# A change to a kernel

A Trainium2 kernel in raw Bass. Each change is traced through the code before it is run; then its result is given, and at the end why.

## The kernel

This version passes the check below. Parts that the changes do not touch are left out, as marked.

~~~python
from contextlib import ExitStack
import numpy as np
import concourse.bass as bass
from concourse import mybir
F32 = mybir.dt.float32
U32 = mybir.dt.uint32
BF16 = mybir.dt.bfloat16
ALU = mybir.AluOpType
ACT = mybir.ActivationFunctionType
AX = mybir.AxisListType.X
B, S, H = 16, 256, 128
L = S - 2
T = B * L
W2 = 2 * L
NT = B // 2
C = L // 2
BN = H // 2
E = 8
# ... lines 19 to 22 left out
NH, D = 8, 64
# ... lines 24 to 26 left out
WIDE = 4
WHOLE = 32
PARTS = (0, 64, 96)
class Kit:
    def __init__(self, nc, ins, out):
        self.nc, self.ins, self.out = nc, ins, out
        self.norms = 0
        self.to_load, self.lasting = [], []
    def semaphore(self, phase, name):
        if self.phase is not phase:
            self.phase, mine = phase, []
            self.phase_semaphores = mine
            phase.callback(self.end_phase, mine)
        self.phase_semaphores.append(self.nc.alloc_semaphore(name))
        return self.phase_semaphores[-1]
    def ahead(self, ctx, tag, tiles):
        semaphore = self.nc.alloc_semaphore(f"{tag}_loaded")
# ... lines 44 to 48 left out
    def load_ahead(self, sp):
        for tile, source, semaphore in self.to_load:
            sp.dma_start(tile[tuple(slice(None) for _ in tile.shape)], self.ins[source]).then_inc(semaphore, 16)
        self.to_load = []
# ... lines 53 to 56 left out
LN_STAGES = ("centred", "squares", "var", "log", "scale", "scaled")
# ... lines 58 to 63 left out
    for count in counts:
        if not isinstance(count, int):
            engine.to_reg(count)
def cols(t, width):
    return bass.ds(t * width, width)
def token_mixer(k):
    nc = k.nc
    N = 2 * S
    with ExitStack() as ctx:
        def sb(name, shape):
            return ctx.enter_context(nc.sbuf_tensor(name, shape, F32))
        def sem(name):
            return k.semaphore(ctx, name)
# ... lines 77 to 84 left out
        lanes = range(WIDE)
# ... lines 86 to 88 left out
        squares = [sb(f"squares{u}", [H, N]) for u in lanes]
        scale = [sb(f"scale{u}", [H, N]) for u in lanes]
        normed = [sb(f"normed{u}", [H, N]) for u in lanes]
        second = [sb(f"second{u}", [H, N]) for u in lanes]
        pairmax = [sb(f"pairmax{u}", [H, 2, S - 1]) for u in lanes]
        acc = [[ctx.enter_context(nc.psum_tensor(f"tok_p{u}_{n}", [128, 512], F32)) for n in range(2)]
               for u in lanes]
        loaded, x_loaded, pad_zero = sem("tok_loaded"), sem("x_loaded"), sem("pad_zero")
# ... lines 97 to 100 left out
        ln = [{n: sem(f"tok_ln{j}_{n}") for n in LN_STAGES}
              for j in range(3)]
        block = ctx.enter_context(nc.Block())
        @block.sync
        def _(sp):
            w = k.ins
            for dst, src in ((w_compress[:, :], w["w_compress"]), (w_main[:, :, :], w["w_main"]),
                             (w_expand[:, :], w["w_expand"]), (w_up[:, :], w["tok_up"]),
                             (w_down[:, :], w["tok_down"]), (vec[:, :], w["tok_vec"])):
                sp.dma_start(dst, src).then_inc(loaded, 16)
            for n in range(4):
                sp.dma_start(x[:, n * B * S // 4:(n + 1) * B * S // 4],
                             w["x"][:, n * B * S // 4:(n + 1) * B * S // 4]).then_inc(x_loaded, 16)
# ... lines 114 to 147 left out
        def _(act):
            act.wait_ge(loaded, 16 * 6)
            for step in range(NT // WIDE):
                i = step * WIDE
                for u in lanes:
                    act.wait_ge(s["compressed"], i + u + 1)
                    act.activation(squeezed[u][:, :, 1:S + 1],
                                   acc[u][0][0:BN, :].rearrange("p (b s) -> p b s", b=2),
                                   ACT.Silu, bias=b_compress).then_inc(s["squeezed"], 1)
                for u in lanes:
                    act.wait_ge(s["convolved"], i + u + 1)
                    act.activation(mixed[u][:, :], acc[u][1][0:BN, :], ACT.Silu,
                                   bias=b_main).then_inc(s["mixed"], 1)
                norm_act(act, k, ln[0], i, squares, scale, acc, 1, 0)
                for u in lanes:
                    act.wait_ge(s["up"], i + u + 1)
                    act.activation(mixed[u][:, :], acc[u][1][0:BN, :], ACT.Gelu,
                                   bias=b_up).then_inc(s["gelu"], 1)
                norm_act(act, k, ln[1], i, squares, scale, acc, 1, 0)
                norm_act(act, k, ln[2], i, squares, scale, acc, 1, 0, W2)
        @block.vector
        def _(dve):
# ... lines 170 to 172 left out
            dve.wait_ge(loaded, 16 * 6)
            dve.wait_ge(x_loaded, 16 * 4)
            for step in range(NT // WIDE):
# ... lines 176 to 182 left out
                for u in lanes:
                    dve.wait_ge(ln[0]["scaled"], i + u + 1)
                    dve.tensor_scalar(normed[u][:, :], normed[u][:, :], g1, b1, ALU.mult, ALU.add)\
                        .then_inc(s["norm1"], 1)
                for u in lanes:
                    dve.wait_ge(s["down"], i + u + 1)
                    dve.wait_ge(s["norm1"], i + u + 1)
                    dve.scalar_tensor_tensor(second[u][:, :], acc[u][0][:, :], b_down, normed[u][:, :],
                                             ALU.add, ALU.add).then_inc(s["summed2"], 1)
                norm_dve(dve, ln[1], i, scale, acc, 1, second)
                for u in lanes:
                    dve.wait_ge(ln[1]["scaled"], i + u + 1)
                    dve.tensor_scalar(second[u][:, :], second[u][:, :], g2, b2, ALU.mult, ALU.add)\
                        .then_inc(s["affine2"], 1)
                for u in lanes:
                    y = second[u][:, :].rearrange("p (b s) -> p b s", b=2)
# ... lines 199 to 201 left out
                for u in lanes:
                    dve.wait_ge(s["pairmax"], i + u + 1)
                    dve.tensor_tensor(k.h[:, cols(i + u, W2)].rearrange("p (b s) -> p b s", b=2),
                                      pairmax[u][:, :, 0:L], pairmax[u][:, :, 1:L + 1], ALU.max)\
                        .then_inc(s["pooled"], 1)
                norm_dve(dve, ln[2], i, scale, acc, 1, [k.xn[:, cols(i + u, W2)] for u in lanes], W2)
def norm_pe(pe, k, ln, i, source, ready, squares, acc, at, var, n=512):
    for u in range(len(squares)):
        if ready is not None:
            pe.wait_ge(ready, i + u + 1)
        src = source[u] if n != 512 else source[u][:, 0:n]
        pe.matmul(acc[u][at][:, 0:n], k.centre, src, start=True, stop=True).then_inc(ln["centred"], 1)
    for u in range(len(squares)):
        pe.wait_ge(ln["squares"], i + u + 1)
        pe.matmul(acc[u][var][:, 0:n], k.average, squares[u][:, 0:n],
                  start=True, stop=True).then_inc(ln["var"], 1)
def norm_act(act, k, ln, i, squares, scale, acc, at, var, n=512):
    load_exp_ln(act)
    for u in range(len(squares)):
        act.wait_ge(ln["centred"], i + u + 1)
        act.activation(squares[u][:, 0:n], acc[u][at][:, 0:n], ACT.Square).then_inc(ln["squares"], 1)
    for u in range(len(squares)):
        act.wait_ge(ln["var"], i + u + 1)
        act.activation(scale[u][:, 0:n], acc[u][var][:, 0:n], ACT.Ln, bias=k.eps)\
            .then_inc(ln["log"], 1)
    for u in range(len(squares)):
        act.wait_ge(ln["log"], i + u + 1)
        act.activation(scale[u][:, 0:n], scale[u][:, 0:n], ACT.Exp, scale=-0.5)\
            .then_inc(ln["scale"], 1)
def norm_dve(dve, ln, i, scale, acc, at, out, n=512):
    for u in range(len(out)):
        dve.wait_ge(ln["scale"], i + u + 1)
        dst = out[u] if n != 512 else out[u][:, 0:n]
        dve.tensor_tensor(dst, acc[u][at][:, 0:n], scale[u][:, 0:n], ALU.mult).then_inc(ln["scaled"], 1)
def setup(k):
    nc = k.nc
    with ExitStack() as ctx:
        loaded = k.semaphore(ctx, "const_loaded")
        block = ctx.enter_context(nc.Block())
        @block.sync
        def _(sp):
            sp.dma_start(k.const[:, :], k.ins["const"]).then_inc(loaded, 16)
        @block.vector
# ... lines 245 to 289 stand in the diff
        first, second = sb("first", [C, NC, 1]), sb("second", [C, NC, 1])
        total = sb("total", [C, NC, 1])
# ... lines 292 to 330 stand in the diff
            def link(ins):
                nonlocal count
# ... lines 333 to 396 stand in the diff
    dve.tensor_tensor(rest[64:128], source[64:128], parts[64:128], ALU.subtract).then_inc(done, 1)
    dve.wait_ge(done, before + 2)
    dve.tensor_copy(parts[64:128], rest[64:128]).then_inc(done, 1)
    dve.wait_ge(done, before + 3)
    dve.tensor_tensor(parts[96:128], rest[96:128], parts[96:128], ALU.subtract).then_inc(done, 1)
    dve.wait_ge(done, before + 4)
def attention0(k):
    with ExitStack() as ctx:
        xm = ctx.enter_context(k.nc.sbuf_tensor("xm", [H, B, L + 3], F32))
        tiles = k.ahead(ctx, "ma", {
            "w_in": ([H, 2, H], "in_proj_x"), "w_z": ([H, 2, H], "in_proj_z"),
            "w_bc": ([H, 2, 128], "x_proj_bc"), "w_dtr": ([H, 2, DR], "x_proj_dt"),
            "w_dt": ([DR + 1, 2, H], "dt_proj"), "w_out": ([H, 2, H], "out_proj"),
            "vec": ([H, 2, 2], "mamba_vec"),
            "conv": ([H, 2, 4], "conv_w"), "a": ([H, 2, DS], "a_log")})
        external_attention(k, xm)
        mamba(k, xm, *tiles)
def external_attention(k, xm):
    nc = k.nc
    with ExitStack() as ctx:
        def sb(name, shape, dt=F32):
            return ctx.enter_context(nc.sbuf_tensor(f"ea_{name}", shape, dt))
        def sem(name):
            return k.semaphore(ctx, f"ea_{name}")
        lanes = range(WIDE)
# ... lines 422 to 426 left out
        total = [sb(f"total{u}", [C, 4, 1]) for u in lanes]
        turned = [sb(f"turned{u}", [128, W2]) for u in lanes]
        squares = [sb(f"squares{u}", [H, W2]) for u in lanes]
        scale = [sb(f"scale{u}", [H, W2]) for u in lanes]
        normed = [sb(f"normed{u}", [H, W2]) for u in lanes]
        acc = [[ctx.enter_context(nc.psum_tensor(f"ea_p{u}_{n}", [128, 512], F32)) for n in range(2)]
               for u in lanes]
        loaded, prepared = sem("loaded"), sem("prepared")
        s = {n: sem(n) for n in ("copied", "logits", "top", "shifted", "exps", "total", "recip",
                                 "probs", "turned", "kept", "affine", "gelu", "xm")}
        ln = {n: sem("ln_" + n) for n in LN_STAGES}
        block = ctx.enter_context(nc.Block())
        @block.sync
        def _(sp):
            for dst, src in ((mk, "mk"), (mv, "mv"), (vec, "ea_vec")):
                sp.dma_start(dst[:, :], k.ins[src]).then_inc(loaded, 16)
            k.load_ahead(sp)
        @block.gpsimd
        def _(pool):
            for step in range(NT // WIDE):
                i = step * WIDE
                for u in lanes:
                    pool.wait_ge(s["logits"], i)
                    pool.tensor_copy(xs[u][:, :], k.xn[:, cols(i + u, W2)]).then_inc(s["copied"], 1)
        @block.tensor
        def _(pe):
            pe.wait_ge(loaded, 48)
            pe.matmul(acc[0][0][:, 0:H], mv[:, :], k.centre, start=True, stop=True).then_inc(prepared, 1)
            pe.wait_ge(prepared, 2)
            for step in range(NT // WIDE):
                i = step * WIDE
                pe.wait_ge(s["xm"], i)
                for u in lanes:
# ... lines 460 to 463 left out
                    mm.then_inc(s["logits"], 1)
                for u in lanes:
# ... lines 466 to 469 left out
                    mm.then_inc(s["turned"], 1)
# ... lines 471 to 479 left out
        def _(act):
            for step in range(NT // WIDE):
                i = step * WIDE
                load_exp_ln(act)
                for u in lanes:
                    act.wait_ge(s["shifted"], i + u + 1)
                    act.activation(probs[u][:, :, :], probs[u][:, :, :], ACT.Exp).then_inc(s["exps"], 1)
                for u in lanes:
                    act.wait_ge(s["turned"], i + u + 1)
                    act.activation(turned[u][:, :], acc[u][1][:, 0:W2], ACT.Copy).then_inc(s["kept"], 1)
                norm_act(act, k, ln, i, squares, scale, acc, 0, 1, W2)
                for u in lanes:
                    act.wait_ge(s["affine"], i + u + 1)
                    act.activation(normed[u][:, :], normed[u][:, :], ACT.Gelu).then_inc(s["gelu"], 1)
        @block.vector
        def _(dve):
# ... lines 496 to 499 left out
            for step in range(NT // WIDE):
                i = step * WIDE
                over = lambda t: t[:, :, 0:1].to_broadcast([C, 4, 128])
                rows = lambda u: acc[u][0][0:C, :].rearrange("p (c s) -> p c s", c=4)
# ... lines 504 to 531 left out
def mamba(k, xm, weights, loaded):
    nc = k.nc
    HV = range(2)
    with ExitStack() as ctx:
        def sb(name, shape, dt=F32):
            return ctx.enter_context(nc.sbuf_tensor(f"ma_{name}", shape, dt))
        def sem(name):
            return k.semaphore(ctx, f"ma_{name}")
# ... lines 540 to 556 left out
        psum = lambda n: ctx.enter_context(nc.psum_tensor(f"ma_ps_{n}", [128, 512], F32))
# ... lines 558 to 573 left out
        block = ctx.enter_context(nc.Block())
# ... lines 575 to 580 left out
        NPOOL = 2 * len(POOLED)
# ... lines 582 to 807 left out
        def _(pool):
            pool.wait_ge(pads, N_PADS)
            def tile(t, u, before, more):
                done = t * NS
                for n in range(DS):
# ... lines 813 to 825 left out
                    if n + 2 in POOLED:
                        pool.wait_ge(s["c_kept"], t * N_SPREAD + place_of_b(n + 2) + 1)
                        pool.wait_ge(s["dtx"], 2 * (t + 1))
                        kept = b_kept[(t * NPOOL + pooled_of(n + 2)) // 2 % 2]
# ... lines 830 to 835 left out
        def _(dve):
# ... lines 837 to 843 left out
            for h in HV:
                for tap in range(4):
                    dve.tensor_scalar(scaled_in[:, h, tap, :], w_in[:, h, :], conv[:, h, tap:tap + 1],
                                      None, ALU.mult).then_inc(scaled_w, 1)
            for h in HV:
                dve.tensor_scalar(skip_d[:, h, :], k.ident, vec[:, h, 1:2], None, ALU.mult).then_inc(skips, 1)
            dve.wait_ge(a_exp, 1)
            dve.tensor_scalar(a[:, :, :], a[:, :, :], -1.0, None, ALU.mult).then_inc(a_ready, 1)
# ... lines 852 to 859 left out
            def steps_of_time(t, q):
# ... lines 861 to 864 left out
                for h in HV:
                    dve.wait_ge(s["dt"], 2 * t + h + 1)
                    dve.tensor_tensor(dtx[q][h][:, :], dt[q][h][:, :], xact[q][h][:, :], ALU.mult)\
# ... lines 868 to 872 left out
            def gated(t, q):
                dve.wait_ge(s["y_add"], (t + 1) * NS)
                dve.wait_ge(s["gate"], 2 * t + 2)
                for h in HV:
                    dve.tensor_tensor(y[h][:, :], y_sum[h][:, 0:W2], gate[q][h][:, :], ALU.mult)\
                        .then_inc(s["y"], 1)
            def add(t):
                dve.wait_ge(s["out"], t + 1)
                dve.tensor_tensor(k.h[:, cols(t, W2)], p[0][:, 0:W2], k.h[:, cols(t, W2)], ALU.add)\
                    .then_inc(s["added"], 1)
            def tile(t, u, before, more):
                steps = ahead(t + 1, 1 - u) if more else {}
                if before:
                    steps |= {0: lambda: gated(t - 1, 1 - u), 3: lambda: add(t - 1)}
                done = t * NS
                dve.wait_ge(s["dtx"], 2 * (t + 1))
                def driven_by(n, h):
                    if n not in POOLED:
# ... lines 891 to 893 left out
                        dve.tensor_tensor(dbx[h][:, :, 1:L + 1], two(b_all[:, 0:W2]), two(dtx[u][h][:, :]),
                                          ALU.mult).then_inc(s["dbx"], 1)
                def scanned(n, h):
# ... lines 897 to 903 left out
                    dve.wait_ge(s["da"], done + m + 1)
                    dve.wait_ge(s["hc"], max(done + m - 3, 0))
                    dve.tensor_tensor_scan(line(state[m % 4][:, :, :]), line(decay), line(driven),
                                           0.0, ALU.mult, ALU.add).then_inc(s["scan"], 1)
                for n in range(DS):
                    for h in HV:
                        driven_by(n, h)
                    for h in HV:
                        scanned(n, h)
                    if n in steps:
                        steps[n]()
            run(dve, tile)
            gated(NT - 1, (NT - 1) % 2)
            add(NT - 1)
def experts0(k):
    with ExitStack() as weights:
        routing = k.ahead(weights, "route0", {"w": ([H, E], "router_w"), "b": ([C, E], "router_b")})
# ... lines 921 to 928 stand in the diff
    with ExitStack() as ctx:
        def sb(name, shape, dt=F32):
            return ctx.enter_context(nc.sbuf_tensor(f"ex0_{name}", shape, dt))
        def sem(name):
            return k.semaphore(ctx, f"ex0_{name}")
        gate_up, down, down_bias, bias = weights
        gate_scaled, up_one = sb("gate_scaled", [H, E, 2]), sb("up_one", [H, E, 2])
        sig = [sb(f"sig{n}", [H, W2]) for n in range(2)]
        gelu = [sb(f"gelu{n}", [H, W2]) for n in range(2)]
        inner = [sb(f"inner{n}", [H, W2]) for n in range(2)]
        weighted = [sb(f"weighted{n}", [H, W2]) for n in range(2)]
        psum = lambda n: ctx.enter_context(nc.psum_tensor(f"ex0_{n}", [128, 512], F32))
        gate, up = [psum("gate0"), psum("gate1")], [psum("up0"), psum("up1")]
        weight, total = [psum("weight0"), psum("weight1")], psum("total")
        ready = sem("ready")
        s = {n: sem(n) for n in ("gated", "upped", "spread", "sig", "gelu", "inner", "weighted",
                                 "downed", "added")}
        block = ctx.enter_context(nc.Block())
        halves = [(e, j) for e in range(E) for j in range(2)]
        NHF = len(halves)
        @block.tensor
        def _(pe):
            pe.wait_ge(loaded, 64)
            for t in range(NT):
                done = t * NHF
                x = k.xn[:, cols(t, W2)]
# ... lines 955 to 959 left out
                for n, (e, j) in enumerate(halves):
# ... lines 961 to 970 left out
                    if j == 0:
                        if n >= 4:
                            pe.wait_ge(s["weighted"], done + n - 2)
                        pe.matmul(weight[e % 2][:, 0:W2], k.select[:, e:e + 1].to_broadcast([128, 128]),
                                  k.wt_parts[:, cols(t, W2)], start=True, stop=True)\
                            .then_inc(s["spread"], 1)
                    if n == 0:
                        pe.wait_ge(s["added"], t)
                        pe.matmul(total[:, 0:W2], down_bias[:, :], k.wt[:, cols(t, W2)],
# ... lines 980 to 984 left out
        def _(act):
            act.wait_ge(ready, 2)
            for t in range(NT):
                done = t * NHF
                for n, (e, j) in enumerate(halves):
                    act.wait_ge(s["gated"], done + n + 1)
                    if n >= 2:
                        act.wait_ge(s["gelu"], done + n - 1)
                    act.activation(sig[j][:, :], gate[j][:, 0:W2], ACT.Sigmoid,
                                   bias=gate_scaled[:, e, j:j + 1], scale=1.702).then_inc(s["sig"], 1)
        @block.vector
        def _(dve):
            dve.wait_ge(loaded, 64)
            dve.tensor_scalar(gate_scaled[:, :, :], bias[:, :, 0:2], 1.702, None, ALU.mult)\
                .then_inc(ready, 1)
            dve.tensor_scalar(up_one[:, :, :], bias[:, :, 2:4], 1.0, None, ALU.add).then_inc(ready, 1)
# ... lines 1001 to 1035 left out
def input_projection(k, weights, loaded):
    nc = k.nc
    with ExitStack() as ctx:
        def sb(name, shape, dt=F32):
            return ctx.enter_context(nc.sbuf_tensor(f"ip_{name}", shape, dt))
        def sem(name):
            return k.semaphore(ctx, f"ip_{name}")
        w, vec = weights
        two = lambda name: [sb(f"{name}{u}", [H, W2]) for u in range(2)]
        squares, scale, normed = two("squares"), two("scale"), two("normed")
        last_squares, last_scale = two("last_squares"), two("last_scale")
        bank = [ctx.enter_context(nc.psum_tensor(f"ip_p{n}", [128, 512], F32))[:, 0:W2] for n in range(8)]
# ... lines 1048 to 1053 left out
        xn = lambda t: k.xn[:, t * W2:(t + 1) * W2]
        block = ctx.enter_context(nc.Block())
# ... lines 1056 to 1059 left out
        def _(sp):
            k.load_ahead(sp)
        @block.tensor
        def _(pe):
            def step(first, middle, last):
# ... lines 1065 to 1095 left out
        def _(act):
            load_exp_ln(act)
            def step(first, middle, last):
# ... lines 1099 to 1125 left out
        def _(dve):
            dve.wait_ge(loaded, 32)
            def step(first, middle, last):
# ... lines 1129 to 1147 left out
def feed_forward(k, weights, loaded):
    nc = k.nc
    NB = FF // H
    with ExitStack() as ctx:
        def sb(name, shape, dt=F32):
            return ctx.enter_context(nc.sbuf_tensor(f"ff_{name}", shape, dt))
        def sem(name):
            return k.semaphore(ctx, f"ff_{name}")
        w1, w2, vec = weights
        two = lambda name: [sb(f"{name}{u}", [H, W2]) for u in range(2)]
        squares, scale, normed = two("squares"), two("scale"), two("normed")
        last_squares, last_scale = two("last_squares"), two("last_scale")
        hidden = [[sb(f"hidden{u}{n}", [H, W2]) for n in range(NB)] for u in range(2)]
        bank = [ctx.enter_context(nc.psum_tensor(f"ff_p{n}", [128, 512], F32))[:, 0:W2] for n in range(8)]
# ... lines 1162 to 1166 left out
        xn = lambda t: k.xn[:, t * W2:(t + 1) * W2]
        block = ctx.enter_context(nc.Block())
# ... lines 1169 to 1172 left out
        def _(sp):
            k.load_ahead(sp)
        @block.tensor
        def _(pe):
# ... lines 1177 to 1184 left out
            def step(first, middle, down, last):
# ... lines 1186 to 1219 left out
        def _(act):
# ... lines 1221 to 1228 left out
            def step(first, middle, down, last):
# ... lines 1230 to 1262 left out
        def _(dve):
            dve.wait_ge(loaded, 48)
            def step(first, middle, down, last):
# ... lines 1266 to 1287 left out
def fast_weights(k, layer, weights, loaded, n_loaded):
# ... lines 1289 to 1294 left out
    with ExitStack() as ctx:
        def sb(name, shape, dt=F32):
            return ctx.enter_context(nc.sbuf_tensor(f"{tag}_{name}", shape, dt))
        def sem(name):
            return k.semaphore(ctx, f"{tag}_{name}")
# ... lines 1300 to 1304 left out
        both = lambda name, shape: [per(f"{name}{parity}_", shape) for parity in range(2)]
        top = {n: per("top_" + n, [C, NH, 1]) for n in "kq"}
        total = {n: per("total_" + n, [C, NH, 1]) for n in "kq"}
# ... lines 1308 to 1331 left out
        bank = ctx.enter_context(nc.psum_tensor(f"{tag}_p", [128, 8, 512], F32))
# ... lines 1333 to 1341 left out
        BELOW, CORNER = 2, 1
# ... lines 1343 to 1357 left out
        block = ctx.enter_context(nc.Block())
# ... lines 1359 to 1440 left out
        def _(pe):
# ... lines 1442 to 1445 left out
            def stage(b, par, prepares, inverts, substitutes):
# ... lines 1447 to 1452 left out
                def project(name, u, bk, free, count):
                    if not prepares:
                        return
                    at, n = {"k": (NH * D, NH * D), "q": (0, NH * D), "beta": (3 * NH * D, NH)}[name]
# ... lines 1457 to 1669 left out
        def _(act):
            load_exp_ln(act)
            def stage(b, par, prepares, inverts, substitutes):
# ... lines 1673 to 1677 left out
                def turned(name, u, bk, dst):
# ... lines 1679 to 1722 left out
                if substitutes:
                    act.wait_ge(s["below_sum"], batches)
                    for g in (0, 2):
                        ins = act.activation(below[rows_of(g + 1)], blocks(bank[rows_of(g + 1), BELOW, :]), ACT.Copy)
# ... lines 1727 to 1755 left out
        def _(dve):
            dve.wait_ge(loaded, n_loaded)
            dve.wait_ge(cleared, 1)
            wide = lambda ap: ap.to_broadcast([C, NH, D])
            def stage(b, par, prepares, inverts, substitutes):
                c = b * 2
                bank_of = {"k": PROJ_K, "q": PROJ_Q}
                rows = {"k": k_rows, "q": q_rows}
# ... lines 1764 to 1795 left out
                def rest(u):
                    if substitutes:
                        at = rhs[u][half(1)]
# ... lines 1799 to 1874 left out
                if prepares:
                    dve.wait_ge(s["beta_exp"], b + 1)
                    dve.tensor_scalar(beta[:, :, :, :], beta[:, :, :, :], 1.0, None, ALU.add)\
# ... lines 1878 to 1881 left out
                if prepares:
                    dve.wait_ge(s["beta_one"], b + 1)
                    dve.reciprocal(beta[:, :, :, :], beta[:, :, :, :]).then_inc(s["beta"], 1)
# ... lines 1885 to 1915 left out
                mask_qk(1, 0)
                mask_qk(1, 1)
            stages(dve, stage)
            stage(B + 2, 0, False, False, False)
            if layer == 1:
                dve.wait_ge(s["added"], B)
                dve.tensor_tensor(k.h[:, :], k.h[:, :], k.r[:, :], ALU.add)
MASK_COLS = 128 + 16 * 32
def delta_masks():
    m = np.zeros((128, MASK_COLS), np.float32)
    m[:, 0:128] = np.arange(128)[:, None] <= np.arange(128)[None, :]
    for odd in range(2):
        m[64 * odd:64 * odd + 64, 128:] = np.eye(32, dtype=np.float32)[odd::2].reshape(-1)
    return m
def experts1(k):
    with ExitStack() as weights:
        (gate_w,), gate_loaded = k.ahead(weights, "route1", {"w": ([H, E], "gate_w")})
# ... lines 1933 to 1940 stand in the diff
    with ExitStack() as ctx:
        def sb(name, shape, dt=F32):
            return ctx.enter_context(nc.sbuf_tensor(f"ex1_{name}", shape, dt))
        def sem(name):
            return k.semaphore(ctx, f"ex1_{name}")
        w1, w2, sw1, sw2, b2, vec = weights
        relu = [sb(f"relu{n}", [H, W2]) for n in range(2)]
        weighted = [sb(f"weighted{n}", [H, W2]) for n in range(2)]
        shared = sb("shared", [H, W2])
        psum = lambda n: ctx.enter_context(nc.psum_tensor(f"ex1_{n}", [128, 512], F32))
        hidden, weight = [psum("hidden0"), psum("hidden1")], [psum("weight0"), psum("weight1")]
        hidden_shared, total = psum("hidden_shared"), psum("total")
        s = {n: sem(n) for n in ("hidden", "spread", "relu", "weighted", "summed", "shared_in",
                                 "shared", "total", "added")}
        block = ctx.enter_context(nc.Block())
        @block.tensor
        def _(pe):
            pe.wait_ge(loaded, 16 * 6)
            for t in range(NT):
                done = t * E
                x = k.xn[:, cols(t, W2)]
                def second(e):
# ... lines 1963 to 1968 left out
                for e in range(E):
# ... lines 1970 to 1976 left out
                    pe.matmul(weight[e % 2][:, 0:W2], k.select[:, e:e + 1].to_broadcast([128, 128]),
                              k.wt_parts[:, cols(t, W2)], start=True, stop=True).then_inc(s["spread"], 1)
                    if e == 0:
                        pe.wait_ge(s["added"], t)
                        pe.matmul(total[:, 0:W2], b2[:, :], k.wt[:, cols(t, W2)], start=True, stop=False)
                    else:
                        second(e - 1)
                second(E - 1)
# ... lines 1985 to 1988 left out
        def _(act):
            act.wait_ge(loaded, 16 * 6)
            for t in range(NT):
                done = t * E
                act.wait_ge(s["shared_in"], t + 1)
                act.wait_ge(s["total"], t)
                act.activation(shared[:, :], hidden_shared[:, 0:W2], ACT.Relu, bias=vec[:, E:E + 1])\
                    .then_inc(s["shared"], 1)
                for e in range(E):
                    act.wait_ge(s["hidden"], done + e + 1)
                    if e >= 2:
                        act.wait_ge(s["weighted"], done + e - 1)
                    act.activation(relu[e % 2][:, :], hidden[e % 2][:, 0:W2], ACT.Relu,
                                   bias=vec[:, e:e + 1]).then_inc(s["relu"], 1)
        @block.vector
        def _(dve):
            dve.wait_ge(loaded, 16 * 6)
            for t in range(NT):
                done = t * E
                for e in range(E):
                    dve.wait_ge(s["relu"], done + e + 1)
                    dve.wait_ge(s["spread"], done + e + 1)
                    if e >= 2:
                        dve.wait_ge(s["summed"], done + e - 1)
                    dve.tensor_tensor(weighted[e % 2][:, :], relu[e % 2][:, :], weight[e % 2][:, 0:W2],
                                      ALU.mult).then_inc(s["weighted"], 1)
                dve.wait_ge(s["total"], t + 1)
                dve.scalar_tensor_tensor(k.h[:, cols(t, W2)], total[:, 0:W2], vec[:, E + 1:E + 2],
                                         k.h[:, cols(t, W2)], ALU.add, ALU.add).then_inc(s["added"], 1)
# ... lines 2018 to 2021 left out
        block = ctx.enter_context(nc.Block())
        @block.sync
        def _(sp):
            sp.dma_start(k.out, k.h[:, :]).then_inc(stored, 16)
            sp.wait_ge(stored, 16)
PHASES = [setup, token_mixer, attention0, experts0, attention1, experts1, store]
def build(nc, ins, out, phases=None):
    k = Kit(nc, ins, out)
    with ExitStack() as ctx:
        k.h = ctx.enter_context(nc.sbuf_tensor("h", [H, T], F32))
        k.xn = ctx.enter_context(nc.sbuf_tensor("xn", [H, T], F32))
        k.wt = ctx.enter_context(nc.sbuf_tensor("wt", [E, T], F32))
        k.wt_parts = ctx.enter_context(nc.sbuf_tensor("wt_parts", [128, T], BF16))
        k.select = ctx.enter_context(nc.sbuf_tensor("select", [128, 32], BF16))
        k.const = ctx.enter_context(nc.sbuf_tensor("const", [128, CONST_COLS], F32))
        k.ident = k.const[:, 0:128]
        k.centre = k.const[:, 128:256]
        k.average = k.const[:, 256:384]
        k.eps = k.const[:, 384:385]
# ... lines 2041 to 2043 left out
CONST_COLS = 385 + 32 + 8
# ... lines 2045 to 2083 left out
    for at in PARTS:
# ... lines 2085 to 2116 left out
def kernel(**inputs):
# ... lines 2118 to 2121 left out
    ins = {n: nc.dram_tensor(f"in_{n}", a.shape, mybir.dt.from_np(a.dtype), kind="ExternalInput").ap()
# ... lines 2123 to 2127 left out
~~~

## The check

Each version is built for the chip and then run in the instruction-level simulator with its race detector on. The run must end, and the outputs must be finite and agree with the reference within bounds. A version can fail by a data race, a semaphore race, a deadlock, NaN or inf, wrong values, a read of memory that it has not written, or a refusal by the build. The simulator fills memory that was never written with NaN and refuses most reads of bytes that still belong to an earlier tile.

## Change 1, to the kernel above

~~~diff
--- before.py
+++ after.py
@@ -245,45 +245,21 @@
         def _(dve):
             dve.wait_ge(loaded, 16)
             dve.tensor_copy(k.select[:, :], k.const[:, 385:417])
-def block_norm(k):
-    nc = k.nc
-    name = f"norm{k.norms}"
-    k.norms += 1
-    with ExitStack() as ctx:
-        lanes = range(WIDE)
-        squares = [ctx.enter_context(nc.sbuf_tensor(f"{name}_sq{u}", [H, W2], F32)) for u in lanes]
-        scale = [ctx.enter_context(nc.sbuf_tensor(f"{name}_scale{u}", [H, W2], F32)) for u in lanes]
-        acc = [[ctx.enter_context(nc.psum_tensor(f"{name}_p{u}_{n}", [128, 512], F32)) for n in range(2)]
-               for u in lanes]
-        ln = {n: k.semaphore(ctx, f"{name}_{n}") for n in LN_STAGES}
-        block = ctx.enter_context(nc.Block())
-        @block.sync
-        def _(sp):
-            k.load_ahead(sp)
-        @block.tensor
-        def _(pe):
-            for step in range(NT // WIDE):
-                i = step * WIDE
-                pe.wait_ge(ln["scaled"], i)
-                norm_pe(pe, k, ln, i, [k.h[:, cols(i + u, W2)] for u in lanes], None, squares, acc,
-                        0, 1, W2)
-        @block.scalar
-        def _(act):
-            for step in range(NT // WIDE):
-                norm_act(act, k, ln, step * WIDE, squares, scale, acc, 0, 1, W2)
-        @block.vector
-        def _(dve):
-            for step in range(NT // WIDE):
-                i = step * WIDE
-                norm_dve(dve, ln, i, scale, acc, 0, [k.xn[:, cols(i + u, W2)] for u in lanes], W2)
-def router(k, tag, w, b, loaded, scores):
+def norm_and_route(k, tag, w, b, loaded, scores):
     nc = k.nc
     NC = T // C
+    PER = W2 // C
+    PART = NT // 2
+    RING = 3
     with ExitStack() as ctx:
         def sb(name, shape, dt=F32):
             return ctx.enter_context(nc.sbuf_tensor(f"{tag}_{name}", shape, dt))
         def sem(name):
             return k.semaphore(ctx, f"{tag}_{name}")
+        def psum(name):
+            return ctx.enter_context(nc.psum_tensor(f"{tag}_{name}", [128, 512], F32))
+        squares = [sb(f"sq{n}", [H, W2]) for n in range(RING)]
+        scale = [sb(f"scale{n}", [H, W2]) for n in range(RING)]
         logits, ex = sb("logits", [C, NC, E]), sb("ex", [C, NC, E])
         best, where = sb("best", [C, NC, E]), sb("where", [C, NC, E], U32)
         index = sb("index", [C, NC, E])
@@ -292,39 +268,86 @@
         hot = sb("hot", [C, NC, E])
         wide = sb("wide", [C, NC, 128])
         whole, parted = sb("whole", [C, NC, E]), sb("parted", [C, NC, E], BF16)
-        raw = ctx.enter_context(nc.psum_tensor(f"{tag}_raw", [128, 512], F32))
-        turned = [ctx.enter_context(nc.psum_tensor(f"{tag}_turned{n}", [128, 512], F32)) for n in range(4)]
-        projected, chain = sem("projected"), sem("chain")
-        shifted, exped, spread, turned_done = sem("shifted"), sem("exped"), sem("spread"), sem("turned")
-        kept = sem("kept")
+        centre = [psum(f"centre{n}") for n in range(RING)]
+        var = [psum(f"var{n}") for n in range(2)]
+        raw = [psum(f"raw{n}") for n in range(2)]
+        turned = centre
+        centred, squared, var_done, logged, scaled, normed = (sem(n) for n in (
+            "centred", "squared", "var_done", "logged", "scaled", "normed"))
+        projected, chain, shifted, exped, spread = (sem(n) for n in (
+            "projected", "chain", "shifted", "exped", "spread"))
+        turned_done, kept_parts, kept_whole = sem("turned_done"), sem("kept_parts"), sem("kept_whole")
         block = ctx.enter_context(nc.Block())
         n_loaded = 32 if b is not None else 16
+        part_of = lambda p: slice(p * PART * PER, (p + 1) * PART * PER)
+        @block.sync
+        def _(sp):
+            k.load_ahead(sp)
         @block.tensor
         def _(pe):
-            pe.wait_ge(loaded, n_loaded)
-            for c in range(NC):
-                mm = pe.matmul(raw[0:C, c * E:(c + 1) * E], k.xn[:, c * C:(c + 1) * C], w[:, :],
-                               start=True, stop=True)
-            mm.then_inc(projected, 1)
-            pe.wait_ge(spread, 1)
+            for t in range(NT + 3):
+                if t < NT:
+                    if t >= RING:
+                        pe.wait_ge(normed, t - RING + 1)
+                    pe.matmul(centre[t % RING][:, 0:W2], k.centre, k.h[:, cols(t, W2)],
+                              start=True, stop=True).then_inc(centred, 1)
+                if 0 <= t - 1 < NT:
+                    pe.wait_ge(squared, t)
+                    if t - 1 >= 2:
+                        pe.wait_ge(logged, t - 2)
+                    pe.matmul(var[(t - 1) % 2][:, 0:W2], k.average, squares[(t - 1) % RING][:, :],
+                              start=True, stop=True).then_inc(var_done, 1)
+                if t >= 3:
+                    if t == 3:
+                        pe.wait_ge(loaded, n_loaded)
+                    pe.wait_ge(normed, t - 2)
+                    for c in range((t - 3) * PER, (t - 2) * PER):
+                        mm = pe.matmul(raw[(t - 3) // PART][0:C, c * E:(c + 1) * E], k.xn[:, c * C:(c + 1) * C], w[:, :],
+                                       start=True, stop=True)
+                    mm.then_inc(projected, 1)
             for t in range(NT):
-                if t >= 4:
-                    pe.wait_ge(kept, 2 * (t - 3))
-                for c in range(4):
-                    mm = pe.transpose(turned[t % 4][:, c * C:(c + 1) * C], wide[:, 4 * t + c, :],
+                pe.wait_ge(spread, t // PART + 1)
+                if t >= RING:
+                    pe.wait_ge(kept_parts, t - RING + 1)
+                    pe.wait_ge(kept_whole, t - RING + 1)
+                for c in range(PER):
+                    mm = pe.transpose(turned[t % RING][:, c * C:(c + 1) * C], wide[:, PER * t + c, :],
                                       k.ident[0:C, 0:C])
                 mm.then_inc(turned_done, 1)
         @block.scalar
         def _(act):
             load_exp_ln(act)
-            act.wait_ge(shifted, 1)
-            act.activation(ex[:, :, :], ex[:, :, :], ACT.Exp).then_inc(exped, 1)
+            def softmax(p):
+                act.wait_ge(shifted, p + 1)
+                act.activation(ex[:, part_of(p), :], ex[:, part_of(p), :], ACT.Exp).then_inc(exped, 1)
+            for t in range(NT + 1):
+                if t < NT:
+                    act.wait_ge(centred, t + 1)
+                    if t >= RING:
+                        act.wait_ge(var_done, t - RING + 1)
+                    act.activation(squares[t % RING][:, :], centre[t % RING][:, 0:W2], ACT.Square)\
+                        .then_inc(squared, 1)
+                if t >= 1:
+                    u = t - 1
+                    act.wait_ge(var_done, u + 1)
+                    if u >= RING:
+                        act.wait_ge(normed, u - RING + 1)
+                    act.activation(scale[u % RING][:, :], var[u % 2][:, 0:W2], ACT.Ln, bias=k.eps)\
+                        .then_inc(logged, 1)
+                    act.wait_ge(logged, u + 1)
+                    act.activation(scale[u % RING][:, :], scale[u % RING][:, :], ACT.Exp, scale=-0.5)\
+                        .then_inc(scaled, 1)
+                if t == NT - 1:
+                    softmax(0)
             for t in range(NT):
+                if t == PART:
+                    softmax(1)
                 act.wait_ge(turned_done, t + 1)
                 at = slice(t * W2, (t + 1) * W2)
-                act.activation(k.wt[:, at], turned[t % 4][WHOLE:WHOLE + E, 0:W2], ACT.Copy)\
-                    .then_inc(kept, 1)
-                act.activation(k.wt_parts[:, at], turned[t % 4][:, 0:W2], ACT.Copy).then_inc(kept, 1)
+                if t < PART:
+                    act.activation(k.wt[:, at], turned[t % RING][WHOLE:WHOLE + E, 0:W2], ACT.Copy)\
+                        .then_inc(kept_whole, 1)
+                act.activation(k.wt_parts[:, at], turned[t % RING][:, 0:W2], ACT.Copy).then_inc(kept_parts, 1)
         @block.vector
         def _(dve):
             count = 0
@@ -333,64 +356,97 @@
                 count += 1
                 ins.then_inc(chain, 1)
                 dve.wait_ge(chain, count)
+            def norm(t):
+                dve.wait_ge(scaled, t + 1)
+                dve.tensor_tensor(k.xn[:, cols(t, W2)], centre[t % RING][:, 0:W2], scale[t % RING][:, :],
+                                  ALU.mult).then_inc(normed, 1)
             def over(t, n=E):
-                return t.to_broadcast([C, NC, n])
-            dve.memset(wide[:, :, :], 0.0).then_inc(chain, 1)
-            count += 1
+                return t.to_broadcast([C, PART * PER, n])
+            iota = k.const[0:C, 417:425].rearrange("p (a e) -> p a e", a=1)
+            def take(p):
+                m = part_of(p)
+                dve.wait_ge(projected, (p + 1) * PART)
+                rows = raw[p][0:C, m.start * E:m.stop * E].rearrange("p (c e) -> p c e", e=E)
+                if b is not None:
+                    link(dve.tensor_tensor(logits[:, m, :], rows,
+                                           over(b[:, :].rearrange("p (a e) -> p a e", a=1)), ALU.add))
+                else:
+                    link(dve.tensor_copy(logits[:, m, :], rows))
+                if scores:
+                    link(dve.tensor_reduce(total[:, m, :], logits[:, m, :], AX, ALU.max))
+                    dve.tensor_tensor(ex[:, m, :], logits[:, m, :], over(total[:, m, :]), ALU.subtract)\
+                        .then_inc(shifted, 1)
+            def order(p):
+                m = part_of(p)
+                if scores:
+                    dve.wait_ge(exped, p + 1)
+                    link(dve.tensor_reduce(total[:, m, :], ex[:, m, :], AX, ALU.add))
+                    link(dve.reciprocal(total[:, m, :], total[:, m, :]))
+                    link(dve.tensor_tensor(logits[:, m, :], ex[:, m, :], over(total[:, m, :]), ALU.mult))
+                for c in range(m.start, m.stop):
+                    ins = dve.max(best[:, c, :], logits[:, c, :])
+                link(ins)
+                if not scores:
+                    dve.tensor_tensor(ex[:, m, 0:2], best[:, m, 0:2],
+                                      best[:, m, 0:1].to_broadcast([C, PART * PER, 2]), ALU.subtract)
+                    dve.tensor_tensor(ex[:, m, 2:E], best[:, m, 2:E],
+                                      best[:, m, 0:1].to_broadcast([C, PART * PER, E - 2]), ALU.subtract)\
+                        .then_inc(shifted, 1)
+            def places(p):
+                m = part_of(p)
+                for c in range(m.start, m.stop):
+                    ins = dve.max_index(where[:, c, :], best[:, c, :], logits[:, c, :])
+                link(ins)
+                link(dve.tensor_copy(index[:, m, :], where[:, m, :]))
+            def weigh(p):
+                m = part_of(p)
+                if scores:
+                    link(dve.tensor_tensor(total[:, m, :], best[:, m, 0:1], best[:, m, 1:2], ALU.add))
+                    link(dve.tensor_scalar(total[:, m, :], total[:, m, :], 1e-20, None, ALU.add))
+                    link(dve.reciprocal(total[:, m, :], total[:, m, :]))
+                    link(dve.tensor_tensor(first[:, m, :], best[:, m, 0:1], total[:, m, :], ALU.mult))
+                    link(dve.tensor_tensor(second[:, m, :], best[:, m, 1:2], total[:, m, :], ALU.mult))
+                else:
+                    dve.wait_ge(exped, p + 1)
+                    link(dve.tensor_tensor(total[:, m, :], ex[:, m, 0:1], ex[:, m, 1:2], ALU.add))
+                    link(dve.reciprocal(total[:, m, :], total[:, m, :]))
+                    link(dve.tensor_tensor(first[:, m, :], ex[:, m, 0:1], total[:, m, :], ALU.mult))
+                    link(dve.tensor_tensor(second[:, m, :], ex[:, m, 1:2], total[:, m, :], ALU.mult))
+                link(dve.tensor_tensor(hot[:, m, :], over(iota), over(index[:, m, 0:1]), ALU.is_equal))
+                link(dve.tensor_tensor(hot[:, m, :], hot[:, m, :], over(first[:, m, :]), ALU.mult))
+                link(dve.tensor_tensor(logits[:, m, :], over(iota), over(index[:, m, 1:2]), ALU.is_equal))
+                link(dve.tensor_tensor(logits[:, m, :], logits[:, m, :], over(second[:, m, :]), ALU.mult))
+                link(dve.tensor_tensor(whole[:, m, :], hot[:, m, :], logits[:, m, :], ALU.add))
+                link(dve.tensor_copy(wide[:, m, WHOLE:WHOLE + E], whole[:, m, :]))
+                for at in PARTS:
+                    link(dve.tensor_copy(parted[:, m, :], whole[:, m, :]))
+                    ins = dve.tensor_copy(wide[:, m, at:at + E], parted[:, m, :])
+                    if at != PARTS[-1]:
+                        link(ins)
+                        link(dve.tensor_tensor(whole[:, m, :], whole[:, m, :], parted[:, m, :], ALU.subtract))
+                ins.then_inc(spread, 1)
+            link(dve.memset(wide[:, :, :], 0.0))
+            for t in range(5):
+                norm(t)
             dve.wait_ge(loaded, n_loaded)
-            dve.wait_ge(projected, 1)
-            rows = raw[0:C, 0:NC * E].rearrange("p (c e) -> p c e", e=E)
-            iota = k.const[0:C, 417:425].rearrange("p (a e) -> p a e", a=1)
-            if b is not None:
-                link(dve.tensor_tensor(logits[:, :, :], rows,
-                                       over(b[:, :].rearrange("p (a e) -> p a e", a=1)), ALU.add))
-            else:
-                link(dve.tensor_copy(logits[:, :, :], rows))
+            take(0)
+            norm(5)
             if scores:
-                link(dve.tensor_reduce(total[:, :, :], logits[:, :, :], AX, ALU.max))
-                dve.tensor_tensor(ex[:, :, :], logits[:, :, :], over(total[:, :, :]),
-                                  ALU.subtract).then_inc(shifted, 1)
-                dve.wait_ge(exped, 1)
-                link(dve.tensor_reduce(total[:, :, :], ex[:, :, :], AX, ALU.add))
-                link(dve.reciprocal(total[:, :, :], total[:, :, :]))
-                link(dve.tensor_tensor(logits[:, :, :], ex[:, :, :], over(total[:, :, :]), ALU.mult))
-            for c in range(NC):
-                ins = dve.max(best[:, c, :], logits[:, c, :])
-            link(ins)
-            for c in range(NC):
-                ins = dve.max_index(where[:, c, :], best[:, c, :], logits[:, c, :])
-            link(ins)
-            link(dve.tensor_copy(index[:, :, :], where[:, :, :]))
-            if scores:
-                link(dve.tensor_tensor(total[:, :, :], best[:, :, 0:1], best[:, :, 1:2], ALU.add))
-                link(dve.tensor_scalar(total[:, :, :], total[:, :, :], 1e-20, None, ALU.add))
-                link(dve.reciprocal(total[:, :, :], total[:, :, :]))
-                link(dve.tensor_tensor(first[:, :, :], best[:, :, 0:1], total[:, :, :], ALU.mult))
-                link(dve.tensor_tensor(second[:, :, :], best[:, :, 1:2], total[:, :, :], ALU.mult))
-            else:
-                dve.tensor_tensor(ex[:, :, 0:2], best[:, :, 0:2],
-                                  best[:, :, 0:1].to_broadcast([C, NC, 2]), ALU.subtract)
-                dve.tensor_tensor(ex[:, :, 2:E], best[:, :, 2:E],
-                                  best[:, :, 0:1].to_broadcast([C, NC, E - 2]), ALU.subtract)\
-                    .then_inc(shifted, 1)
-                dve.wait_ge(exped, 1)
-                link(dve.tensor_tensor(total[:, :, :], ex[:, :, 0:1], ex[:, :, 1:2], ALU.add))
-                link(dve.reciprocal(total[:, :, :], total[:, :, :]))
-                link(dve.tensor_tensor(first[:, :, :], ex[:, :, 0:1], total[:, :, :], ALU.mult))
-                link(dve.tensor_tensor(second[:, :, :], ex[:, :, 1:2], total[:, :, :], ALU.mult))
-            link(dve.tensor_tensor(hot[:, :, :], over(iota), over(index[:, :, 0:1]), ALU.is_equal))
-            link(dve.tensor_tensor(hot[:, :, :], hot[:, :, :], over(first[:, :, :]), ALU.mult))
-            link(dve.tensor_tensor(logits[:, :, :], over(iota), over(index[:, :, 1:2]), ALU.is_equal))
-            link(dve.tensor_tensor(logits[:, :, :], logits[:, :, :], over(second[:, :, :]), ALU.mult))
-            link(dve.tensor_tensor(whole[:, :, :], hot[:, :, :], logits[:, :, :], ALU.add))
-            link(dve.tensor_copy(wide[:, :, WHOLE:WHOLE + E], whole[:, :, :]))
-            for at in PARTS:
-                link(dve.tensor_copy(parted[:, :, :], whole[:, :, :]))
-                ins = dve.tensor_copy(wide[:, :, at:at + E], parted[:, :, :])
-                if at != PARTS[-1]:
-                    link(ins)
-                    link(dve.tensor_tensor(whole[:, :, :], whole[:, :, :], parted[:, :, :], ALU.subtract))
-            ins.then_inc(spread, 1)
+                norm(6)
+            order(0)
+            if not scores:
+                norm(6)
+            places(0)
+            norm(7)
+            weigh(0)
+            take(1)
+            order(1)
+            places(1)
+            weigh(1)
+            for t in range(PART, NT):
+                dve.wait_ge(turned_done, t + 1)
+                dve.tensor_copy(k.wt[:, t * W2:(t + 1) * W2], turned[t % RING][WHOLE:WHOLE + E, 0:W2])\
+                    .then_inc(kept_whole, 1)
 def split_in_three(dve, parts, source, rest, done, before):
     dve.tensor_copy(parts, source).then_inc(done, 1)
     dve.wait_ge(done, before + 1)
@@ -921,8 +977,7 @@
         tiles = k.ahead(weights, "ex0", {
             "gate_up": ([H, E, 2 * I0], "gate_up"), "down": ([H, E, 2, H], "down"),
             "down_bias": ([E, H], "down_bias"), "bias": ([H, E, 4], "gate_up_bias")})
-        block_norm(k)
-        router(k, "route0", *routing[0], routing[1], scores=False)
+        norm_and_route(k, "route0", *routing[0], routing[1], scores=False)
         run_experts0(k, *tiles)
 def run_experts0(k, weights, loaded):
     nc = k.nc
@@ -1933,8 +1988,7 @@
         tiles = k.ahead(weights, "ex1", {
             "w1": ([H, E, H], "w1"), "w2": ([H, E, H], "w2"), "sw1": ([H, H], "sw1"),
             "sw2": ([H, H], "sw2"), "b2": ([E, H], "b2"), "vec": ([H, E + 2], "ffn1_vec")})
-        block_norm(k)
-        router(k, "route1", gate_w, None, gate_loaded, scores=True)
+        norm_and_route(k, "route1", gate_w, None, gate_loaded, scores=True)
         run_experts1(k, *tiles)
 def run_experts1(k, weights, loaded):
     nc = k.nc
~~~

### Trace

1. Hunks in order.
 - `block_norm` is removed: its blocks, 8 PSUM banks, LN semaphores and `load_ahead` block go with it. `router` becomes `norm_and_route`, with `PER`, `PART`, `RING`, and `squares`/`scale` rings of 3.
 - The PSUM set becomes `centre` x3, `var` x2, `raw` x2, with `turned = centre`. There are 14 semaphores, and `load_ahead` moves into the new sync block.
 - PE: a pipelined loop `range(NT + 3)`, then transposes with ring 3 and waits on `spread`, `kept_parts`, `kept_whole`.
 - ACT: Square, Ln and Exp per tile, `softmax(p)` twice, and copies of `wt` for t<4 and of `wt_parts` for all t.
 - DVE: `norm`, `take`, `order`, `places`, `weigh`, then `wt` copies for t=4..7.
 - Two call sites are changed.

2. Constants. L=254, T=4064, W2=508, C=127, NC=32, PER=4, PART=4, NT=8. PSUM: 3+2+2=7 banks of 8. The widest `raw` column is 32*8=256, and turned columns end at 4*127=508, both inside 512. `raw[1]` is written at columns c*8 for c=16..31, which are 128..256. `take(1)` reads `m.start * E:m.stop * E` = 128:256, so they match. SBUF growth is the 6 ring tiles of 2032 B alongside about 24 KB of router tiles. The sum with all weights cannot be formed because some sizes are left out, but the growth is small.

3. Loads. Both `k.ahead` sets are queued before `norm_and_route`, and its sync block issues them. PE waits `loaded, n_loaded` at t=3 before the first use of `w`, and DVE waits before `b`. Route0 has two tiles and 32; route1 has one tile and 16. The counts agree.

4. Centre ring. PE at t=3 waits normed>=1 and overwrites centre[0] (tile 0, read by `norm(0)`). Was ACT's Square also done with it? At t=1 PE waited squared>=1. At t=6: normed>=4 covers tile 3, and squared>=5 was seen at t=5. At t=7: normed>=5. Square and `norm` never meet in a bank, because `norm` waits `scaled`, which follows that tile's `squared` through `var_done`.

5. Var and squares rings. Tile 2 goes to var[0] after logged>=1 (t=3, `logged, t - 2`), and tile 7 goes to var[1] after logged>=6, which is tile 5. Square of tile 3 waits var_done>=1, and of tile 7 var_done>=5. Ln of tile 3 into scale[0] waits normed>=1, and of tile 7 normed>=5. Each value names exactly the previous owner. The in-place Exp waits `logged, u + 1`.

6. Does the software pipeline stall? `take(0)` needs projected>=4, given by PE at t=6. That trip needs normed>=4, squared>=6 and logged>=4. ACT at t=5 squares tile 5 after centred>=6, from PE t=5, which needs normed>=3. DVE has issued `norm(0..4)` already, so `take(0)` is reached. Next, `norm(5)` needs scaled>=6 from ACT t=6, whose var_done>=6 comes from PE t=6 before its projection. No cycle.

7. `softmax(0)` sits on ACT at t=7, after scaled reaches 7. With scores, `shifted` came from `take(0)`, and `norm(6)` needs scaled>=7, issued before the softmax; `order(0)` then waits exped>=1. Without scores, `shifted` comes from `order(0)` after `norm(5)`, which needs only scaled>=6. In both, `norm(7)` needs scaled>=8 from ACT t=8, past the softmax. PE t=8 supplies var_done 8 from squared>=8 and logged>=6, with PE t=7's projection needing normed>=5. Both variants advance.

8. Projection tail. PE t=9 needs normed>=7 and t=10 normed>=8, both given before `weigh(0)`. Projected reaches 8, so `take(1)` can pass. PE writes raw[1] while DVE reads raw[0] in `take(0)`: different banks. Every matmul is start=True with no accumulation, so clearing a bank's written-bits does no harm.

9. Handover of centre to turned. The first transpose into centre[0] follows PE's normed>=8 and squared>=8, so tiles 5, 6 and 7 have been fully read. Transposes 0..3 wait spread>=1 and read wide chunks 0..15. DVE's `weigh(1)` writes chunks 16..31: disjoint. The full memset of `wide` is linked at the start, long before `spread`.

10. `kept_whole` has two incrementing engines: ACT for t<4 and DVE for t>=4. Could DVE's increment for tile 4 stand in for ACT's tile 2 or 3? DVE reaches its final loop only after exped>=2 (`order(1)` with scores, `weigh(1)` without). ACT issues `softmax(1)` at t==4, behind its copies of tiles 0..3, and the ScalarE queue is strict FIFO. So all four ACT increments precede DVE's first. PE at t=4 waits spread>=2 as well, at t=5 kept_whole>=3, and at t=7 >=5, which is exactly DVE's tile 4. The wait is unambiguous.

11. Does `softmax(1)` close a loop? It waits shifted>=2. With scores that is from `take(1)` and otherwise from `order(1)`; neither needs transposes. ACT tiles 0..3 need transposes behind spread>=1 only, and kept counts 1 at t=3. No cycle.

12. DVE internal hazards. `link` covers the reads that follow each write of `total`, `best`, `where`, `index`, `hot`, `logits`, `whole` and `parted`. Among the unlinked ones: the subtraction into `ex` is read by DVE only after `exped`; the last `wide` copy of `weigh(0)` is followed by `take(1)`, which touches part 1 slices only. Runs of `dve.max` link only the last, on an engine the Trainium skill calls strict FIFO, where the increment fires on completion. Broadcast shapes are [127,16,n] on both sides. `ex[:, m, 0:2]` and `2:E` together cover all 8 columns that Exp reads.

13. New pairing for t=4..7: ACT reads `turned[t % RING][:, 0:W2]` and DVE reads `turned[t % RING][WHOLE:WHOLE + E, 0:W2]`, both released by turned_done>=t+1. Both touch quadrant 1 of one bank, and nothing orders them. The Trainium skill's PSUM page says that two engines reading one bank and quadrant at once raise a collision on silicon. The check runs in the simulator with a race detector. Neither access writes PSUM, and the destinations `k.wt` and `k.wt_parts` differ. Whether read against read is reported is not settled by any printed line, so this remains open. The next overwriter waits for both kept counts, so no write overlaps either read.

14. Operand legality. DVE copies PSUM fp32 partitions 32..39 to `k.wt` partitions 0..7, one PSUM input, engine permitted. The transpose of [127,128] with a 127x127 identity gives [128,127]. Names such as `route0_sq0` do not meet `route0_w`, nor `centre0` any printed one.

15. Weighing. Ring waits, start-up, both softmax variants, the handover and the shared `kept_whole` all close. The riskiest new access is the double read of `turned` for t>=4. It is ordered against its writers by `turned_done` and by `pe.wait_ge(kept_whole, t - RING + 1)`, but not between the two readers. A conventional detector needs a write for a race, so a pass is likelier, with B the main alternative.

Verdict before the run: it passes the check (chance of passing: 76 in 100).

### Result

The version failed with a data race.

~~~text
PsumBankConflict: PSUM bank conflict (core 0): Activation READ(route0_centre1) and the earlier DVE READ(route0_centre1) both use PSUM bank 1, partitions 32-63, and nothing orders them: the earlier instruction is DVE instruction #791 and engine Activation is only synchronized with DVE instructions through #790.
Prior Instruction I-7024 : DVE TensorCopy wait:S[route0_turned_done]>=5 out=[dt.float32@wt_set+2032:[[4064, 8], [1, 508]]] in=[dt.float32@route0_centre1_set+16384:[[512, 8], [1, 508]]]  update:S[route0_kept_whole]++1
Current Instruction I-6841 : ACT Activation wait:S[route0_turned_done]>=5 out=[dt.bfloat16@wt_parts_set+2032:[[4064, 128], [1, 508]]] in=[dt.float32@route0_centre1_set:[[512, 128], [1, 508]], 0, 1, 0] func=ActivationFunctionType.Copy  update:S[route0_kept_parts]++1
~~~

## Trying a fix

Step 13 found this pair: DVE #791, with `S[route0_turned_done]>=5`, copies partitions 32-39 of `route0_centre1`, tile 4, while Activation reads the same bank after the same wait. The readers need an order; the single-writer count `kept_parts` supplies it on DVE.

~~~diff
--- before.py
+++ after.py
@@ -446,4 +446,5 @@
             for t in range(PART, NT):
                 dve.wait_ge(turned_done, t + 1)
+                dve.wait_ge(kept_parts, t + 1)
                 dve.tensor_copy(k.wt[:, t * W2:(t + 1) * W2], turned[t % RING][WHOLE:WHOLE + E, 0:W2])\
                     .then_inc(kept_whole, 1)
~~~

Only Activation increments `kept_parts`, once per tile, so `t + 1` puts its read of tile t before DVE's. Activation needs only the transpose, and PE at t=7 needs tile 4 from both engines, so no cycle forms. The wait also places DVE's `kept_whole` increments after Activation's four. The remaining risk is a later fault in the scored variant, `route1`, which the stop may have hidden. Chance of passing: 88 in 100.

The patched version passed the check.

The run confirms that the added wait closes the reported conflict and that `route1` hid no later fault; the patched version was not run on a chip. The patch cures the fault. It gives up the overlap of the two reads of one tile. The kept `turned_done` wait is now redundant, since ACT increments `kept_parts` only after its own `turned_done` wait. ACT's copy of tile 4 also stands behind `softmax(1)`, which waits for `shifted` from DVE; DVE gives that count before this loop, so there is still no cycle. In place of the added wait, an ACT wait on `kept_whole` at `t + 1`, for t>=4, would also order the readers; both waits together would deadlock.

## Why change 1 failed

The deciding rule is on the Trainium skill's PSUM page: two engines in one bank and quadrant at once conflict, reads against reads included. The old router had ACT do both copies, so one in-order engine separated them. A chip would be harmed if the reads overlap: the page measures `PSUM_COLLISION` and wrong data for a ScalarE read with a VectorE read.

The trace in hindsight. Step 13 left its pair open: "Whether read against read is reported is not settled by any printed line". The PSUM page names reads against reads, and step 13 had itself cited it. With `turned_done` as the only gate on both sides, that pointed to a failure. Step 15 made the error worse: it assumed that a detector needs a write, and so ranked a pass above the failure.

Step 4's "Square and `norm` never meet in a bank" is sound for that pair, and the same test applied to the two late copies fails.

Step 10's claim that four ACT increments precede DVE's first holds, but it orders ACT's copies of tiles 0 to 3 only, not the tile 4 reads.

To carry over. When a change moves one of two PSUM reads to another engine, look for an order between the two readers, direct or through another engine, wherever they share a bank and quadrant; a shared wait on the producer alone leaves a bank and quadrant conflict even with no write.
